# A change to a kernel

A Trainium2 kernel in Tile. Each change is traced through the code before it is run; then its result is given, and at the end why.

## The inputs

From the reference program:

~~~python
kernel_name = 'mk_decoder_preln_d2_seqx_r8_7d9336'
~~~

The reference program's inputs, by name, type and shape:

~~~text
x: float32 [4, 256, 256]
itok_BxS_13_99985: int32 [4, 256]
ctx_2048: float32 [4, 256, 256]
L0_attn_w_qkv: float32 [256, 768]
L0_attn_w_out: float32 [256, 256]
L0_attn_decay_param: float32 [16]
L0_ffn_W_up: float32 [1024, 256]
L0_ffn_b_up: float32 [1024]
L0_ffn_W_down: float32 [128, 1024]
L0_ffn_b_down: float32 [128]
L0_ffn_W_q: float32 [1024, 128]
L0_ffn_keys: float32 [8, 45, 2, 64]
L0_ffn_down_embed: float32 [2048, 128]
L0_ffn_up_embed: float32 [2048, 256]
L1_attn_conv_w: float32 [3, 256, 192]
L1_attn_conv_b: float32 [192]
L1_attn_wq: float32 [64, 8, 64]
L1_attn_bq: float32 [8, 64]
L1_attn_wk: float32 [64, 8, 64]
L1_attn_bk: float32 [8, 64]
L1_attn_wv: float32 [64, 8, 64]
L1_attn_bv: float32 [8, 64]
L1_attn_wo: float32 [8, 64, 64]
L1_attn_bo: float32 [64]
L1_attn_proj_w: float32 [64, 256]
L1_attn_proj_b: float32 [256]
L1_xattn_Wq: float32 [256, 256]
L1_xattn_bq: float32 [256]
L1_xattn_Wkv: float32 [256, 512]
L1_xattn_bkv: float32 [512]
L1_xattn_Wp: float32 [256, 256]
L1_xattn_bp: float32 [256]
L1_ffn_gate_w: float32 [16, 256]
L1_ffn_bias: float32 [16]
L1_ffn_shared_w1: float32 [176, 256]
L1_ffn_shared_w3: float32 [176, 256]
L1_ffn_shared_w2: float32 [256, 176]
L1_ffn_w1: float32 [16, 176, 256]
L1_ffn_w3: float32 [16, 176, 256]
L1_ffn_w2: float32 [16, 256, 176]
~~~

## The kernel

This version passes the check below. Parts that the changes do not touch are left out, as marked.

~~~python
import math
from contextlib import ExitStack
from types import SimpleNamespace
import numpy as np
import concourse.bass as bass
import concourse.tile as tile
from concourse import mybir
from concourse.masks import make_identity
F32 = mybir.dt.float32
BF16 = mybir.dt.bfloat16
I32 = mybir.dt.int32
U32 = mybir.dt.uint32
U8 = mybir.dt.uint8
AF = mybir.ActivationFunctionType
ALU = mybir.AluOpType
AX = mybir.AxisListType
PSUM = bass.MemoryType.PSUM
P = 128
D = 256
NT = 8
T = NT * P
NB = 4
EPS = 1e-5
ROUND = 12582912.0
VOCAB, NTE = 12500, 4
PH, PK, NKEY, PD = 8, 8, 45, 128
PM, PN = 64, 32
PQ = 16
AH, AW, ABLK = 8, 64, 16
XH, XD, UN = 16, 16, 6
NE, EI = 16, 176
GROUPS = ((0, 1, 2, 3, 4, 5), (6, 7))
NG, GMAX = len(GROUPS), 6
NSL = [2 * len(g) + NE - 1 for g in GROUPS]
MOST = (16, 11)
NQ = 8
EH = EI - P
N = T // NB
def bc(ap, axis, n):
    shape = list(ap.shape)
    shape.insert(axis, n)
    return ap.unsqueeze(axis).to_broadcast(shape)
class Clock:
    HOP = 0.15
    def __init__(self, nc):
        self.free = dict.fromkeys(("tensor", "scalar", "vector", "gpsimd", "sync"), 0.0)
        self.t = self.end = 0.0
        self.last = None
        for name in self.free:
            setattr(self, name, self._Engine(self, name, getattr(nc, name)))
    class _Engine:
        def __init__(self, clock, name, engine):
            self.clock, self.name, self.engine = clock, name, engine
        def __getattr__(self, op):
            emit = getattr(self.engine, op)
            def timed(*args, **kw):
                out = args[0] if args else kw["out"]
                self.clock.note(self.name, op, out, args, kw)
                return emit(*args, **kw)
            return timed
    def note(self, engine, op, out, args, kw):
        if engine == "sync":
            return
        n = math.prod(out.shape[1:])
        src = args[1] if len(args) > 1 and hasattr(args[1], "shape") else kw.get("in_", out)
        late = 0.0
        if engine == "tensor":
            held, moved = (args[1], args[2]) if op == "matmul" else (args[1], args[1])
            turns = 1 if moved.dtype != F32 else 4 if op == "matmul" else 2
            m = math.prod(held.shape[1:])
            cost = max(turns * n, turns * m if turns > 1 else 60) / 2100.0
            if m <= 64:
                cost *= 0.5
            late = 0.2
        elif engine == "scalar":
            cost = 0.2 + n * 0.00083 + (0.2 if "accum_out" in kw else 0)
        elif op == "indirect_dma_start":
            cost = 1.25
        elif engine == "gpsimd":
            cost = 0.3 + n * (0.0022 if op == "tensor_tensor" else 0.0008 if op == "memset" else 0.0012)
        elif op in ("max", "max_index", "tensor_reduce"):
            src = args[1] if op != "max_index" else args[2]
            cost = 0.15 + 0.00104 * math.prod(src.shape[1:]) + (0.09 if op == "max_index" else 0)
        elif op == "reciprocal":
            cost = 0.1 + 0.0064 * n
        elif op == "tensor_tensor_scan":
            cost = 0.16 + 0.0022 * n
        else:
            quick = op in ("tensor_scalar", "tensor_copy") and src.space != PSUM
            cost = 0.15 + (0.00054 if quick else 0.00104) * n
        self.cost = cost
        if self.last not in (None, engine):
            self.t = self.end + self.HOP
        start = max(self.free[engine], self.t)
        self.free[engine] = start + cost
        self.end = max(self.end, start + cost + late)
        self.last = engine
    def when(self, engine):
        return min(self.free["scalar"], self.free["vector"]) if engine == "either" else self.free[engine]
    def leave(self, out, src, scale=None, bias=None):
        n = math.prod(out.shape[1:])
        now = max(self.t, self.end)
        if max(now, self.free["scalar"]) + 0.2 + n * 0.00083 <= max(now, self.free["vector"]) + 0.15 + n * 0.00104:
            if scale is None and bias is None:
                self.scalar.copy(out, src)
            else:
                func = AF.Copy if bias is None else AF.Identity
                self.scalar.activation(out, src, func, **{k: v for k, v in (("scale", scale), ("bias", bias)) if v is not None})
        elif scale is None and bias is None:
            self.vector.tensor_copy(out, src)
        else:
            v, op = (scale, ALU.mult) if bias is None else (bias, ALU.add)
            self.vector.tensor_scalar(out, src, v, None, op)
    def weave(self, streams):
        live = self.live = list(streams)
        while live:
            able = []
            for s in live:
                t = s.t
                engine, wait = s.wait
                if wait is not None:
                    at = wait()
                    if at is None:
                        continue
                    t = max(t, at)
                able.append((max(t, self.when(engine)), t, s))
            _, t, s = min(able, key=lambda x: (x[0] - x[2].lead, x[2].rank, x[1]))
            self.now = s
            self.t = self.end = t
            self.last = None
            try:
                s.wait = next(s.gen)
            except StopIteration:
                live.remove(s)
                s.done = self.end
            s.t = self.end + self.HOP
    def fork(self, *gens):
        made = [Stream(g, (self.now.lead, self.now.rank), self.end + self.HOP) for g in gens]
        self.live.extend(made)
        yield "vector", lambda: max(s.done for s in made) if all(s.done is not None for s in made) else None
    def begin(self, gen):
        self.live.append(Stream(gen, (self.now.lead, self.now.rank), self.end + self.HOP))
        yield "gpsimd", None
class Stream:
    def __init__(self, gen, order=(0.0, 5), start=0.0):
        (self.lead, self.rank), self.gen, self.t, self.done = order, gen, start, None
        self.wait = "vector", None
class Banks:
    def __init__(self, clock, items):
        self.clock, self.free, self.held, self.leaving = clock, {i: 0.0 for i in items}, {}, set()
    def ready(self, n=1):
        return lambda: None if len(self.free) < n else sorted(self.free.values())[n - 1]
    def take(self, shape, dtype=F32):
        while not self.free:
            yield "tensor", self.ready()
        item = min(self.free, key=self.free.get)
        self.clock.t = max(self.clock.t, self.free.pop(item))
        pool, tag = item
        t = pool.tile(shape, dtype, name=tag.rstrip("0123456789"), tag=tag)
        self.held[id(t)] = item, t
        return t
    def several(self, n, shape, dtype=F32):
        while len(self.free) < n:
            yield "tensor", self.ready(n)
        made = []
        for _ in range(n):
            made.append((yield from self.take(shape, dtype)))
        return made
    def give(self, t):
        item, _ = self.held.pop(id(t))
        if item in self.leaving:
            self.leaving.remove(item)
        else:
            self.free[item] = self.clock.end
    def leave(self, items):
        self.leaving = {i for i in items if i not in self.free}
        for i in items:
            self.free.pop(i, None)
class Sets:
    def __init__(self, clock, n):
        self.clock, self.free = clock, dict.fromkeys(range(n), 0.0)
    def take(self):
        while not self.free:
            yield "tensor", lambda: min(self.free.values()) if self.free else None
        k = min(self.free, key=self.free.get)
        self.clock.t = max(self.clock.t, self.free.pop(k))
        return k
    def give(self, k):
        self.free[k] = self.clock.end
def decoder(ctx, tc, a, out):
    nc = tc.nc
    ck = Clock(nc)
    te_, ve_, se_, ge_ = ck.tensor, ck.vector, ck.scalar, ck.gpsimd
    base = ctx.enter_context(tc.tile_pool(name="base", bufs=1))
    dram = ctx.enter_context(tc.tile_pool(name="dram", bufs=1, space=bass.MemoryType.DRAM))
    front_ctx = ctx.enter_context(ExitStack())
    keep_ctx = ctx.enter_context(ExitStack())
    attend_ctx = ctx.enter_context(ExitStack())
    work_ctx = ctx.enter_context(ExitStack())
    late_ctx = ctx.enter_context(ExitStack())
    unit_ctx = ctx.enter_context(ExitStack())
    fin_ctx = ctx.enter_context(ExitStack())
    held_ctx = ctx.enter_context(ExitStack())
    A = SimpleNamespace(turned=None, scored=None, folded=None, cleared=[], spare=[], planned={}, mapped={}, loaded=None)
    wa = front_ctx.enter_context(tc.tile_pool(name="wa", bufs=1, side="right"))
    def load(pool, name, shape, view=None, dtype=F32):
        s = pool.tile(shape, dtype, name="w_" + name, tag="w_" + name)
        nc.sync.dma_start(s, a[name] if view is None else view)
        return s
    def rows(name):
        return a[name].rearrange("(k p) n -> p k n", p=P)
    xt = [base.tile([P, D], F32, name=f"x{t}", tag=f"x{t}") for t in range(NT)]
    def load_x(b):
        for t in (2 * b, 2 * b + 1):
            nc.sync.dma_start(xt[t], a["x"][t * P:(t + 1) * P, :])
    load_x(0)
    w_qkv = load(wa, "w_qkv", [P, 2, 3 * D], rows("w_qkv"))
    decay_in = load(wa, "decay", [P, 2])
    load_x(1)
    w_out = load(wa, "w_out", [P, 2, D], rows("w_out"))
    tok = load(wa, "tok", [P, NT], dtype=I32)
# ... lines 222 to 224 left out
    kvw = kv_ctx.enter_context(tc.tile_pool(name="kvw", bufs=1))
# ... lines 226 to 236 left out
    ident = base.tile([P, P], F32, name="ident", tag="ident")
    make_identity(nc, ident)
    identb = base.tile([P, P], BF16, name="identb", tag="identb")
    make_identity(nc, identb)
    iota16 = base.tile([P, NE], F32, name="iota16", tag="iota16")
    nc.gpsimd.iota(iota16, pattern=[[1, NE]], base=0, channel_multiplier=0,
                   allow_small_or_imprecise_dtypes=True)
    headones = wa.tile([P, P // XD, XD], F32, name="headones", tag="headones")
# ... lines 245 to 249 left out
    lower = base.tile([P, P], BF16, name="lower", tag="lower")
# ... lines 251 to 253 left out
    ones = base.tile([P, P], BF16, name="ones", tag="ones")
    nc.gpsimd.memset(ones, 1.0)
    iotat = base.tile([P, max(NSL)], F32, name="iotat", tag="iotat")
    nc.gpsimd.iota(iotat, pattern=[[1, max(NSL)]], base=0, channel_multiplier=0,
                   allow_small_or_imprecise_dtypes=True)
    iotar = base.tile([P, P], BF16, name="iotar", tag="iotar")
    nc.gpsimd.iota(iotar, pattern=[[1, P]], base=0, channel_multiplier=0, allow_small_or_imprecise_dtypes=True)
    rown = base.tile([P, 1], F32, name="rown", tag="rown")
    nc.gpsimd.iota(rown, pattern=[[0, 1]], base=0, channel_multiplier=1, allow_small_or_imprecise_dtypes=True)
    tilen = base.tile([P, GMAX * 2], F32, name="tilen", tag="tilen")
    nc.gpsimd.iota(tilen, pattern=[[1, GMAX], [0, 2]], base=0, channel_multiplier=0,
                   allow_small_or_imprecise_dtypes=True)
    sv = base.tile([P, 2], F32, name="sv", tag="sv")
    mhalf = base.tile([P, 2], F32, name="mhalf", tag="mhalf")
    nc.vector.memset(mhalf, -0.5)
    row64 = base.tile([P, 1], F32, name="row64", tag="row64")
    nc.vector.tensor_copy(row64, rown)
    nc.vector.tensor_scalar(row64[PM:P], row64[PM:P], float(PM), None, ALU.subtract)
    iotam = base.tile([P, PM], F32, name="iotam", tag="iotam")
    nc.gpsimd.iota(iotam, pattern=[[1, PM]], base=0, channel_multiplier=0, allow_small_or_imprecise_dtypes=True)
    fr = front_ctx.enter_context(tc.tile_pool(name="fr", bufs=1, side="right"))
    psum_ctx = ctx.enter_context(ExitStack())
    score_ctx = ctx.enter_context(ExitStack())
    psp = psum_ctx.enter_context(tc.tile_pool(name="psp", bufs=1, space=PSUM))
    bank_ctx = ctx.enter_context(ExitStack())
    psf = bank_ctx.enter_context(tc.tile_pool(name="psf", bufs=1, space=PSUM))
    kept, passed = [(psp, f"f{i}") for i in range(3)], [(psf, f"f{i}") for i in range(3, 7)]
    bank = Banks(ck, kept + passed)
    both = psp.tile([P, 2, D], F32, name="accs", tag="accs")
    accs = [both[:, i] for i in range(2)]
    nc.vector.memset(both, 0.0)
    def layernorm_T(pool, sfx, bank, tiles, dst, col0=0, store=None):
        fine = sfx[0] in "lr"
        n = len(tiles)
        mv = pool.tile([P, n, 2], F32, name="ln_mv", tag="ln_mv" + sfx)
        for i, t in enumerate(tiles):
            st = pool.tile([P, 6], F32, name="ln_st", tag="ln_st" + sfx, bufs=2)
# ... lines 291 to 294 left out
        ve = pool.tile([P, n], F32, name="ln_ve", tag="ln_ve" + sfx)
        ve_.tensor_scalar(ve, mv[:, :, 1], EPS, None, ALU.add)
        rstd = pool.tile([P, n], F32, name="ln_rstd", tag="ln_rstd" + sfx)
        ge_.tensor_tensor(rstd, ve, mhalf[:, 0:n], ALU.pow)
        yield "vector", None
        nmr = pool.tile([P, n], F32, name="ln_nmr", tag="ln_nmr" + sfx)
# ... lines 301 to 303 left out
        for i, t in enumerate(tiles):
            xn = pool.tile([P, D], F32, name="ln_xn", tag="ln_xn" + sfx, bufs=2)
# ... lines 306 to 320 left out
    dec = wa.tile([P, 2], F32, name="dec", tag="dec")
# ... lines 322 to 324 left out
    tokf = wa.tile([P, NT], F32, name="tokf", tag="tokf")
    nc.vector.tensor_copy(tokf, tok)
    ge = wa.tile([P, NTE + 1, NT], F32, name="ge", tag="ge")
# ... lines 328 to 331 left out
    emask = wa.tile([P, NTE, NT], F32, name="emask", tag="emask")
    nc.vector.tensor_tensor(emask, ge[:, 0:NTE, :], ge[:, 1:NTE + 1, :], ALU.subtract)
    nc.vector.tensor_scalar(emask, emask, 0.5, None, ALU.mult)
    M = SimpleNamespace(at=None)
    rowsT, mdram, picked, known, hTs_, hready, dense_, added = {}, {}, {}, {}, {}, {}, {}, {}
    fronts_left = [NB]
    def front(b):
        tiles = (2 * b, 2 * b + 1)
        o_ = str(b % 2)
        def t2(shape, name):
            return fr.tile(shape, F32, name=name, tag="f2" + o_, bufs=6)
        def own(shape, dtype, name, bufs=1):
            return fr.tile(shape, dtype, name=name, tag=name + o_, bufs=bufs)
        def brief(shape, dtype, name):
            return fr.tile(shape, dtype, name=name, tag=name)
# ... lines 347 to 455 left out
        hT = hTs_[b] = M.pool.tile([P, N], F32, name="hT", tag="hT", bufs=2)
# ... lines 457 to 485 left out
        def choose(i, t):
# ... lines 487 to 527 left out
            mdram[t] = dram.tile([P, PH * PK], U8, name=f"mdram{t}", tag=f"mdram{t}")
# ... lines 529 to 548 left out
        rowsT[b] = M.pool.tile([P, 3, 2, 64], F32, name="rowsT", tag="rowsT", bufs=2)
        se_.copy(rowsT[b], tq)
        bank.give(tq)
        known[b] = ck.end
        fronts_left[0] -= 1
        yield "vector", None
    summed, wide, chosen, drawn = {}, {}, {}, set()
    halves = (slice(0, 64), slice(64, 128))
    def tables():
        yield "vector", lambda: kv_done[0] if kv_done else None
        kv_ctx.close()
        M.pool = mix_ctx.enter_context(tc.tile_pool(name="mix", bufs=1))
        M.dt = load(M.pool, "dt", [P, PN, PM])
        M.ut = M.pool.tile([P, PN // 2, D], F32, name="w_ut", tag="w_ut")
# ... lines 563 to 565 left out
        M.zt = M.pool.tile([P, 64, 2, PN], F32, name="zt", tag="zt")
        M.parts = M.pool.tile([P, PQ, 2, 2, PN], F32, name="parts", tag="parts")
# ... lines 568 to 571 left out
        M.at = ck.end
# ... lines 573 to 592 left out
    def mixing(k, step):
        def fetch(j):
            b, c = j // 4, j % 4
            idx = M.pool.tile([P, 2 * PQ, PH * PK], U8, name="idx", tag=f"idx{k}")
            for i in range(2):
                src = mdram[2 * b + i][c * 32:(c + 1) * 32, :].rearrange("(o t) k -> o (t k)", o=1)
                nc.sync.dma_start(idx[halves[i]].rearrange("p t k -> p (t k)"), src.to_broadcast([64, 32 * PH * PK]))
            return idx, ck.end + 3.0
        held = None
        for j in range(k, NB * 4, step):
            b, c = j // 4, j % 4
            yield "vector", lambda: known.get(b)
            idx, landed = held or fetch(j)
            rT = rowsT[b][:, :, :, c * PQ:(c + 1) * PQ]
            turned = rT.rearrange("p j i q -> p j q i")
            jj = M.pool.tile([P, PQ, 2, PN], F32, name="jj", tag=f"jj{k}")
            ve_.tensor_tensor(jj, bc(bc(iotam[:, :PN], 1, 2), 1, PQ), bc(turned[:, 1], 3, PN), ALU.is_equal)
            yield "vector", None
            ways = []
            for i in range(2):
                aa = M.pool.tile([P, PQ, PM], F32, name="aa", tag=f"aa{k}{i}")
# ... lines 614 to 619 left out
            for h in range(2):
                for u in range(2):
                    (ge_ if h else ve_).tensor_scalar(ats[h][:, u], ix[:, h, u], row64, None, ALU.is_equal)
                yield "tensor", None
            held = fetch(j + step) if (j + step) // 4 in known else None
            sp = yield from bank.several(2, [P, PQ // 2, 2, PN])
            w = M.pool.tile([P, PQ, 2], F32, name="wq", tag=f"wq{k}")
# ... lines 627 to 636 left out
            for h in range(2):
# ... lines 638 to 640 left out
                bank.give(sp[h])
            ve_.tensor_tensor(w, w, turned[:, 2], ALU.mult)
            yield "scalar", None
            th = M.pool.tile([P, PQ, 2], F32, name="tq", tag=f"tq{k}")
# ... lines 645 to 653 left out
            if ("w", b) not in wide:
                wide["w", b] = M.pool.tile([P, 2, PN // 2, P], F32, name="ww", tag="ww")
# ... lines 656 to 675 left out
    def blend():
        for b in range(NB):
# ... lines 678 to 685 left out
            for i in range(2):
                t = 2 * b + i
                ve_.tensor_tensor(xt[t], acc[i], xt[t], ALU.add)
                bank.give(acc[i])
                added[t] = ck.end
            yield "vector", None
    def quantise(pool, src, scale, tag, k=0):
        v = src.rearrange("p i (h d) -> p (i h) d", d=XD)
        s = (pool if tag == "k" else A.keep).tile([P, 2 * XH], F32, name="qs_" + tag, tag=f"qs_{tag}{k}", bufs=2)
# ... lines 695 to 698 left out
        r = pool.tile([P, 2 * XH], F32, name="qr", tag=f"qr{k}")
# ... lines 700 to 711 left out
    KV = SimpleNamespace()
    kv_done = []
    def keys_values():
        fr = kvw
        vi = kvw.tile([P, NT, D], BF16, name="vi", tag="vi")
        KV.kdram = dram.tile([P, 8, T], BF16, name="kdram", tag="kdram")
        KV.vdram = dram.tile([P, NT, D], BF16, name="vdram", tag="vdram")
        k3 = fr.tile([P, 2 * XH, 4, XD], BF16, name="k3", tag="k3")
        nc.gpsimd.memset(k3, 0.0)
        for b in range(NB):
# ... lines 722 to 727 left out
            k1 = fr.tile([P, 2, D], F32, name="k1", tag="k1")
# ... lines 729 to 742 left out
            kb = fr.tile([P, 8, N], BF16, name="kb", tag="kb", bufs=2)
# ... lines 744 to 752 left out
        for c in range(2):
            v1 = fr.tile([P, T], F32, name="v1", tag="v1")
# ... lines 755 to 765 left out
            rv = fr.tile([P, 1], F32, name="rv", tag="rv", bufs=2)
# ... lines 767 to 770 left out
            vb = fr.tile([P, T], BF16, name="vb", tag="vb")
# ... lines 772 to 783 left out
    def turn():
        yield "vector", lambda: None if fronts_left[0] else max(known.values())
        front_ctx.close()
        A.keep = keep_ctx.enter_context(tc.tile_pool(name="keep", bufs=1, side="right"))
        wb = attend_ctx.enter_context(tc.tile_pool(name="wb", bufs=1, side="right"))
        A.conv_w = load(wb, "conv_w", [P, 2, 3 * 192], rows("conv_w"))
        A.conv_bqk = load(wb, "conv_bqk", [P, 1])
        A.conv_bv = load(wb, "conv_bv", [AW, 1])
        A.wqk = load(wb, "wqk", [P, 2, AH * AW])
        A.bq = load(wb, "bq", [P, 4])
        A.bk = load(wb, "bk", [P, 4])
        A.bq8 = wb.tile([P, 4], F32, name="bq8", tag="bq8")
        A.wo = load(wb, "wo", [P, 4, AW], rows("wo"))
        A.wvo = wb.tile([P, AH, AW], F32, name="wvo", tag="wvo")
        A.bo = load(wb, "bo", [AW, 1])
        A.proj_w = load(wb, "proj_w", [P, D])
        A.wq = load(wb, "wq", [P, 2, D], rows("wq"))
        A.bq_b = load(wb, "bxq", [P, D], a["bxq"].to_broadcast([P, D]))
        cmask = wb.tile([P, P // ABLK, ABLK], F32, name="cmask", tag="cmask")
# ... lines 803 to 807 left out
        A.mask = wb.tile([P, 2, ABLK], F32, name="mask", tag="mask")
# ... lines 809 to 812 left out
        A.work = work_ctx.enter_context(tc.tile_pool(name="work", bufs=1, side="right"))
        A.turned, A.L = [None, None], []
        def stream_memory(pool, k):
            L = SimpleNamespace(k=k, pool=pool)
            L.vT = pool.tile([P, N], F32, name="vT", tag=f"vT{k}")
            L.xp = pool.tile([P, 2, N + 2], F32, name="xp", tag=f"xp{k}")
            L.mT = [pool.tile([P, P], F32, name="mT", tag=f"mT{k}{i}") for i in range(2)]
            L.qh = pool.tile([P, 2, 4, N], F32, name="qh", tag=f"qh{k}")
# ... lines 821 to 825 left out
            A.L.append(L)
            A.turned[k] = ck.end
        A.pT = [A.work.tile([P, AH, P], F32, name="pT", tag=f"pT{i}") for i in range(2)]
        nc.sync.dma_start(A.pT[1], a["wvT"])
        stream_memory(A.work, 0)
        yield "gpsimd", None
        A.q3 = A.work.tile([P, 2 * XH, 4, XD], BF16, name="q3", tag="q3")
        ge_.memset(A.q3.rearrange("p h j d -> p (h j d)").bitcast(F32), 0.0)
        A.sets, A.turns = Sets(ck, 2), Sets(ck, 1)
# ... lines 835 to 843 left out
        A.folded = ck.end
        yield "gpsimd", None
        stream_memory(A.work, 1)
        yield "vector", lambda: added.get(NT - 1)
        bank.leave(passed)
        yield "vector", lambda: None if bank.leaving else ck.end
        bank_ctx.close()
        mix_ctx.close()
        A.ps = score_ctx.enter_context(tc.tile_pool(name="ps", bufs=1, space=PSUM))
        A.sc = Banks(ck, [(A.ps, "sc0"), (A.ps, "sc1")])
        wd = late_ctx.enter_context(tc.tile_pool(name="wd", bufs=1))
        A.rt = late_ctx.enter_context(tc.tile_pool(name="rt", bufs=1))
        A.re = late_ctx.enter_context(tc.tile_pool(name="re", bufs=1))
        A.late = unit_ctx.enter_context(tc.tile_pool(name="late", bufs=1))
        KV.kT = A.late.tile([P, 8, T], BF16, name="kT", tag="kT")
        KV.vi = A.late.tile([P, NT, D], BF16, name="vi", tag="vi")
# ... lines 860 to 863 left out
        A.qT = [A.late.tile([P, 2, 8, P], BF16, name="qT", tag=f"qT{i}") for i in range(NQ)]
        A.wp = load(wd, "wp", [P, 2, D], rows("wp"))
        A.bp_b = load(wd, "bp", [P, D], a["bp"].to_broadcast([P, D]))
        A.gate = load(wd, "gate", [P, 2, NE], rows("gate"))
        A.gbias = load(wd, "gbias", [P, NE], a["gbias"].to_broadcast([P, NE]))
        A.s13 = load(wd, "s13", [P, 2, 2 * EI], rows("s13"))
        A.s2a = load(wd, "s2a", [P, D])
        A.s2b = load(wd, "s2b", [P, D])
        A.junk = wd.tile([P, T], BF16, name="junk", tag="junk")
        A.oh = wd.tile([P, NT, 2, NE], F32, name="oh6", tag="oh6")
        A.top = wd.tile([P, NT, 2], F32, name="top", tag="top")
        A.hT = wd.tile([P, 2, P], F32, name="hT6", tag="hT6")
        ge_.memset(A.hT, 0.0)
        A.gsel = wd.tile([P, NT, 2], F32, name="gsel", tag="gsel")
        A.rank = wd.tile([P, NT, NE], F32, name="rank", tag="rank")
        A.took = wd.tile([P, NT, NE], BF16, name="took", tag="took")
        A.prior = wd.tile([P, NG, GMAX + 1, NE], BF16, name="prior", tag="prior")
        ge_.memset(A.prior[:, :, 0, :], 0.0)
        A.one16 = wd.tile([P, NE], F32, name="one16", tag="one16")
        ge_.memset(A.one16, 1.0)
        zero = wd.tile([P, D], F32, name="zero", tag="zero")
        ge_.memset(zero, 0.0)
        for g, y in enumerate(ys):
            nc.sync.dma_start(y[MOST[g] * P:, :].rearrange("(n p) d -> p n d", p=P), bc(zero, 1, NSL[g] + 1 - MOST[g]))
        A.slot, A.smap, A.te, A.count = ([wd.tile([P, n[g]], I32, name=name, tag=f"{name}{g}") for g in range(NG)]
                                         for name, n in (("slot", [2 * len(g) for g in GROUPS]), ("smap", NSL),
                                                         ("te", NSL), ("count", [1] * NG)))
        A.scored = ck.end
        for q in A.qT:
            yield "gpsimd", None
            ge_.memset(q.rearrange("p o c q -> p (o c q)").bitcast(F32), 0.0)
            A.cleared.append(ck.end)
        yield "tensor", lambda: max(qready.values()) if len(qready) == NT and len(A.spare) == NB else None
        work_ctx.close()
        attend_ctx.close()
        we = held_ctx.enter_context(tc.tile_pool(name="we", bufs=1, side="right"))
        A.w13 = we.tile([P, NE, 2, 2 * EI], F32, name="w13", tag="w13")
        A.w2a = we.tile([P, NE, D], F32, name="w_w2a", tag="w_w2a")
        A.w2b = we.tile([EH, NE, D], F32, name="w_w2b", tag="w_w2b")
# ... lines 903 to 905 left out
        A.loaded = ck.end + 30.0
        yield "vector", None
    qready, nunits, crossed = {}, dict.fromkeys(range(NT), 0), {}
    QT, SQ, NSQ, DSQ, SUMS = {}, {}, {}, {}, {}
    def local_attention(b, L):
        tiles = (2 * b, 2 * b + 1)
# ... lines 912 to 921 left out
        qk = work.tile([P, N], F32, name="qk", tag=f"qk{L.k}")
# ... lines 923 to 927 left out
        kh = work.tile([P, 4, N], F32, name="kh", tag=f"kh{L.k}")
# ... lines 929 to 947 left out
        def within(i, t):
# ... lines 949 to 954 left out
            vo = A.work.tile([P, AH, AW], F32, name="vo", tag=f"vo{own}")
# ... lines 956 to 965 left out
            pr = A.work.tile([P, AH, 32], F32, name="pr", tag=f"pr{own}")
            ve_.tensor_tensor(pr, psc, bc(A.mask.rearrange("p g j -> p (g j)"), 1, AH), ALU.add)
            bank.give(psc)
            nm = A.work.tile([P, AH], F32, name="nm", tag=f"nm{own}")
# ... lines 970 to 975 left out
            sm = A.work.tile([P, AH], F32, name="sm", tag=f"sm{own}")
# ... lines 977 to 1005 left out
        q1 = work.tile([P, 2, D], F32, name="q1", tag=f"q1{L.k}")
# ... lines 1007 to 1011 left out
        nsq = A.keep.tile([P, 2 * XH], F32, name="nsq", tag=f"nsq{L.k}", bufs=2)
        ve_.tensor_scalar(nsq, sq, -1.0, None, ALU.mult)
        dsq = A.keep.tile([P, 2 * XH], F32, name="dsq", tag=f"dsq{L.k}", bufs=2)
# ... lines 1015 to 1018 left out
        for i, t in enumerate(tiles):
            yield "tensor", lambda: (summed.get(("x", t - NQ)) if t >= NQ else A.cleared[t] if t < len(A.cleared) else None)
            tp = yield from bank.take([P, 8, P], BF16)
            for c in range(8):
# ... lines 1023 to 1029 left out
            SUMS[t] = A.late.tile([P, XH], F32, name="sums", tag="sums", bufs=NT)
            qready[t] = ck.end
            yield "vector", None
        A.turns.give(own)
        A.spare.append(b)
    def locals_(k):
        for b in range(k, NB, 2):
            yield "vector", lambda: (None if A.turned is None or A.turned[k] is None or 2 * b + 1 not in added
                                     else max(A.turned[k], added[2 * b + 1]))
            yield from local_attention(b, A.L[k])
    def units(k, n):
        work = A.late
        for j in range(k, NT * XH, n):
            t, h = j // XH, j % XH
            yield "tensor", lambda: qready.get(t)
            o, c = h % 2, h // 2
            psc = yield from A.sc.take([P, T])
# ... lines 1047 to 1050 left out
            nb = work.tile([P, 1], F32, name="nb", tag=f"nb{k}")
# ... lines 1052 to 1054 left out
            e = work.tile([P, T], U8, name="e", tag=f"e{k}")
# ... lines 1056 to 1066 left out
            qqT = work.tile([P, 8, P], BF16, name="qqT", tag=f"qqT{k}")
# ... lines 1068 to 1075 left out
    def cross_out():
        yield "vector", lambda: A.scored
        work = A.rt
        for t in range(NT):
            yield "vector", lambda: qready.get(t)
            ve_.tensor_tensor(xt[t], xt[t], A.bp_b, ALU.add)
            yield "vector", lambda: summed.get(("x", t))
            ve_.reciprocal(SUMS[t], SUMS[t])
            ao = work.tile([P, D], F32, name="ao", tag="ao")
            ve_.tensor_tensor(ao.rearrange("p (h d) -> p h d", d=XD),
                              accs[t % 2].rearrange("p (h d) -> p h d", d=XD), bc(SUMS[t], 2, XD), ALU.mult)
            if t + 2 < NT:
                ve_.memset(accs[t % 2], 0.0)
            summed["o", t] = ck.end
            yield "tensor", None
            tpo = yield from bank.take([P, 2, P])
            for c in range(2):
                te_.transpose(tpo[:, c, :], ao[:, c * P:(c + 1) * P], ident)
            yield "scalar", None
            aoT = work.tile([P, 2, P], F32, name="aoT", tag="aoT")
            for c in range(2):
                ck.leave(aoT[:, c, :], tpo[:, c, :], scale=sv[:, c:c + 1])
                yield "either", None
            bank.give(tpo)
            yield "tensor", None
            po = yield from bank.take([P, D])
            for c in range(2):
                te_.matmul(po, aoT[:, c, :], A.wp[:, c, :], start=(c == 0), stop=(c == 1))
            yield "vector", None
            ve_.tensor_tensor(xt[t], po, xt[t], ALU.add)
            bank.give(po)
            crossed[t] = ck.end
    xs = [dram.tile([len(ts) * P, D], F32, name="xs", tag=f"xs{g}") for g, ts in enumerate(GROUPS)]
    ys = [dram.tile([(n + 1) * P, D], F32, name="ys", tag=f"ys{g}") for g, n in enumerate(NSL)]
    where = {t: (g, i) for g, ts in enumerate(GROUPS) for i, t in enumerate(ts)}
    ready, doing, shared_ = {}, {}, set()
    def route(t):
        g, at = where[t]
        work, oh, gsel, rank, took, prior = A.rt, A.oh[:, t], A.gsel[:, t], A.rank, A.took, A.prior[:, g]
        xnT = work.tile([P, 2, P], F32, name="xnT6", tag="xnT6", bufs=2)
# ... lines 1116 to 1120 left out
        sg = work.tile([P, NE], F32, name="sg", tag="sg", bufs=2)
# ... lines 1122 to 1126 left out
        rt = work.tile([P, NE], F32, name="rt", tag="rt")
        ve_.tensor_tensor(rt, sg, A.gbias, ALU.add)
        m8 = work.tile([P, 8], F32, name="m8", tag="m8")
        ve_.max(m8, rt)
        i8 = work.tile([P, 8], U32, name="i8", tag="i8")
# ... lines 1132 to 1144 left out
    def shared():
        for t in range(NT):
            yield "vector", lambda: ready[t][2] if t in ready else None
            work, oh, gs = A.rt, A.oh[:, t], A.gsel[:, t]
            xnT, sg, _ = ready[t]
            sw = work.tile([P, 2, NE], F32, name="sw", tag="sw")
            ve_.tensor_tensor(sw, bc(iota16, 1, 2), bc(A.top[:, t], 2, NE), ALU.is_equal)
            ve_.tensor_tensor(sw, sw, bc(sg, 1, 2), ALU.mult)
            ve_.tensor_reduce(gs, sw, AX.X, ALU.add)
            ws = work.tile([P, 1], F32, name="ws", tag="ws")
            ve_.tensor_tensor(ws, gs[:, 0:1], gs[:, 1:2], ALU.add)
            ve_.reciprocal(ws, ws)
            ve_.tensor_scalar(gs, gs, ws, None, ALU.mult)
            yield "tensor", None
            ph = yield from bank.take([P, 2, EI])
            for k in range(2):
                te_.matmul(ph.rearrange("p j n -> p (j n)"), xnT[:, k, :], A.s13[:, k, :], start=(k == 0), stop=(k == 1))
            doing[t] = ck.end
            yield "scalar", None
            hd = work.tile([P, EI], F32, name="hd6", tag="hd6")
            se_.activation(hd, ph[:, 0, :], AF.Tanh, scale=0.5)
            yield "vector", None
            ve_.scalar_tensor_tensor(hd, hd, 1.0, ph[:, 0, :], ALU.add, ALU.mult)
            ve_.tensor_tensor(hd, hd, ph[:, 1, :], ALU.mult)
            bank.give(ph)
            yield "tensor", None
            tp = yield from bank.take([P, 2, P])
            te_.transpose(tp[:, 0, :], hd[:, 0:P], ident)
            te_.transpose(tp[0:EH, 1, :], hd[:, P:EI], ident)
            yield "scalar", None
            hT = A.hT
            se_.copy(hT[:, 0], tp[:, 0])
            se_.copy(hT[0:EH, 1], tp[0:EH, 1])
            bank.give(tp)
            yield "tensor", None
            py = yield from bank.take([P, D])
            te_.matmul(py, hT[:, 0, :], A.s2a, start=True, stop=False)
            te_.matmul(py, hT[:, 1, :], A.s2b, start=False, stop=True)
            yield "vector", None
            ve_.scalar_tensor_tensor(xt[t], py, 0.5, xt[t], ALU.mult, ALU.add)
            bank.give(py)
            shared_.add(t)
            yield "vector", None
    def routes():
        for t in range(NT):
            yield "vector", lambda: None if t not in crossed or t > 1 and t - 2 not in doing else max(
                crossed[t], doing.get(t - 2, 0.0))
            yield from route(t)
            if t == GROUPS[where[t][0]][-1]:
                yield from plan(where[t][0])
    def plan(g):
        work, most, nsl, n = A.rt, MOST[g], NSL[g], len(GROUPS[g])
        tiles = slice(GROUPS[g][0], GROUPS[g][-1] + 1)
        pcn = yield from bank.take([P, NE])
        te_.matmul(pcn, ones, A.prior[:, g, n, :], start=True, stop=True)
        yield "vector", None
        nti = work.tile([P, NE], I32, name="nti", tag="nti")
# ... lines 1202 to 1204 left out
        ntf = work.tile([P, NE], F32, name="ntf", tag="ntf")
        ve_.tensor_copy(ntf, nti)
        last = work.tile([P, NE], F32, name="last", tag="last")
        ve_.tensor_tensor_scan(last, A.one16, ntf, 0.0, ALU.mult, ALU.add)
        base_ = work.tile([P, NE], F32, name="base_", tag="base_")
# ... lines 1210 to 1216 left out
        slotf = work.tile([P, n * 2], F32, name="slotf", tag=f"slotf{n}")
        ve_.tensor_reduce(slotf, oh.rearrange("p t j e -> p (t j) e"), AX.X, ALU.add)
        slot = A.slot[g]
        ve_.tensor_copy(slot, slotf)
        yield "vector", None
        place = work.tile([P, 2, n * 2], I32, name="place", tag=f"place{n}")
        ve_.tensor_scalar(place[:, 0, :], slot, P - 1, None, ALU.bitwise_and)
        ve_.tensor_scalar(place[:, 1, :], slot, 7, None, ALU.logical_shift_right)
        placef = work.tile([P, 2, n * 2], F32, name="placef", tag=f"placef{n}")
        ve_.tensor_copy(placef, place)
        ident_ = work.tile([P, n * 2, 2, nsl], BF16, name="ident_", tag=f"ident_{n}")
# ... lines 1228 to 1232 left out
        for tj in range(n * 2):
            ohs = work.tile([P, P], BF16, name="ohs", tag="ohs", bufs=4)
# ... lines 1235 to 1238 left out
        part0 = work.tile([P, nsl], F32, name="part0", tag=f"part{n}")
# ... lines 1240 to 1243 left out
        A.mapped[g] = ck.end
        yield "vector", None
        past = work.tile([P, nsl, NE], F32, name="past", tag=f"past{n}")
        ve_.tensor_tensor(past, bc(iotat[:, :nsl], 2, NE), bc(last, 1, nsl), ALU.is_ge)
        tef = work.tile([P, nsl], F32, name="tef", tag=f"tef{n}")
        ve_.tensor_reduce(tef, past, AX.X, ALU.add)
        ve_.tensor_scalar(A.te[g], tef, float(NE - 1), None, ALU.min)
        A.planned[g] = ck.end
        yield "vector", None
        ve_.tensor_scalar(A.count[g], last[:, NE - 1:NE], float(most), 0.0, ALU.subtract, ALU.max)
        if g:
            ve_.tensor_tensor(A.count[g], A.count[g - 1], A.count[g], ALU.max)
        yield "vector", None
    stored, left = {}, [MOST[g] for g in range(NG)]
    def expert_of(g, i):
        return nc.values_load(A.te[g][0:1, i:i + 1], engines=[mybir.EngineType.PE], min_val=0, max_val=NE - 1,
                              skip_runtime_bounds_check_because="a count, limited to the last expert above")
    def fetch_rows(g, i, xr):
        ge_.indirect_dma_start(out=xr, out_offset=None, in_=xs[g],
                               in_offset=bass.IndirectOffsetOnAxis(ap=A.smap[g][:, i:i + 1], axis=0))
    def routed(g, i, work, k, xr, landed):
        yield "tensor", lambda: None if g not in A.planned else max(A.planned[g], A.loaded, landed)
        tp = yield from bank.take([P, 2, P])
        for c in range(2):
            te_.transpose(tp[:, c, :], xr[:, c * P:(c + 1) * P], ident)
        yield "either", None
        xrT = work.tile([P, 2, P], F32, name="xrT", tag=f"xrT{k}")
        ck.leave(xrT, tp)
        bank.give(tp)
        yield "tensor", None
        e = expert_of(g, i)
        ph = yield from bank.take([P, 2, EI])
        for c in range(2):
            te_.matmul(ph.rearrange("p j n -> p (j n)"), xrT[:, c, :], A.w13[:, bass.ds(e, 1), c, :],
                       start=(c == 0), stop=(c == 1))
        yield "scalar", None
        hd = work.tile([P, EI], F32, name="rhd", tag=f"rhd{k}")
        se_.activation(hd, ph[:, 0, :], AF.Tanh, scale=0.5)
        yield "vector", None
        ve_.scalar_tensor_tensor(hd, hd, 1.0, ph[:, 0, :], ALU.add, ALU.mult)
        ve_.tensor_tensor(hd, hd, ph[:, 1, :], ALU.mult)
        bank.give(ph)
        yield "tensor", None
        tp = yield from bank.take([P, 2, P])
        te_.transpose(tp[:, 0, :], hd[:, 0:P], ident)
        te_.transpose(tp[0:EH, 1, :], hd[:, P:EI], ident)
        yield "either", None
        hT = work.tile([P, 2, P], F32, name="rhT", tag=f"rhT{k}")
        ck.leave(hT[:, 0, :], tp[:, 0, :])
        ck.leave(hT[0:EH, 1, :], tp[0:EH, 1, :])
        bank.give(tp)
        yield "tensor", None
        py = yield from bank.take([P, D])
        te_.matmul(py, hT[:, 0, :], A.w2a[:, bass.ds(e, 1), :], start=True, stop=False)
        te_.matmul(py, hT[0:EH, 1, :], A.w2b[:, bass.ds(e, 1), :], start=False, stop=True)
        yield "either", None
        yr = work.tile([P, D], F32, name="ryr", tag=f"ryr{k}")
        ck.leave(yr, py, scale=0.5)
        bank.give(py)
        nc.sync.dma_start(ys[g][i * P:(i + 1) * P, :], yr)
        left[g] -= 1
        if left[g] == 0:
            stored[g] = ck.end + 3.0
    def beside(k, n):
        for g in range(NG - 1):
            yield "gpsimd", lambda: None if g not in A.mapped or A.loaded is None else A.mapped[g]
            for i in range(k, MOST[g], n):
                yield "gpsimd", None
                xr = A.re.tile([P, D], F32, name="xr", tag=f"xr{k}")
                fetch_rows(g, i, xr)
                yield from routed(g, i, A.re, k, xr, ck.end + 3.0)
    def ending():
        g = NG - 1
        yield "gpsimd", lambda: summed.get(("o", NT - 1))
        unit_ctx.close()
        A.fin = fin_ctx.enter_context(tc.tile_pool(name="fin", bufs=1))
        score_ctx.close()
        pse = psum_ctx.enter_context(tc.tile_pool(name="pse", bufs=1, space=PSUM))
        for i in range(4):
            bank.free[pse, f"f{3 + i}"] = ck.end
        yield "gpsimd", lambda: A.mapped.get(g)
        for i in range(MOST[g]):
            xr = A.fin.tile([P, D], F32, name="xr", tag=f"xre{i}")
            fetch_rows(g, i, xr)
            yield from ck.begin(routed(g, i, A.fin, f"e{i % 4}", xr, ck.end + 3.0))
    def gather(g, t, j, work, tag, slot):
        yg = work.tile([P, D], F32, name="yg", tag=tag)
        ge_.indirect_dma_start(out=yg, out_offset=None, in_=ys[g],
                               in_offset=bass.IndirectOffsetOnAxis(ap=slot[:, 2 * t + j:2 * t + j + 1], axis=0))
        return yg
    def combine():
        for g, ts in enumerate(GROUPS):
            yield "gpsimd", lambda: stored.get(g)
            yield "gpsimd", lambda: None if any(t not in shared_ for t in ts) or g == NG - 2 and NG - 1 not in A.mapped else 0.0
            work, held = (A.re, []) if g < NG - 1 else (A.fin, [])
            for i, t in enumerate(ts):
                for j in range(2):
                    held.append((t, j, gather(g, i, j, work, f"yg{i % 2}{j}", A.slot[g]), ck.end + 3.0))
                    yield "gpsimd", None
                if i % 2 or t == ts[-1]:
                    for t_, j, yg, landed in held:
                        yield "vector", lambda: landed
                        ve_.scalar_tensor_tensor(xt[t_], yg, A.gsel[:, t_, j:j + 1], xt[t_], ALU.mult, ALU.add)
                        if j:
                            nc.sync.dma_start(out[t_ * P:(t_ + 1) * P, :], xt[t_])
                    held = []
                    yield "gpsimd", None
    def chain(*gens):
        for g in gens:
            yield from g
    def follow(b):
        if b >= 2:
            yield "vector", lambda: known.get(b - 2)
        yield from front(b)
    def after_turn(gen, *args):
        yield "vector", lambda: A.scored
        yield from gen(*args)
    with tc.manual_schedule(engines={mybir.EngineType.PE, mybir.EngineType.Activation, mybir.EngineType.DVE, mybir.EngineType.Pool}):
        lead = dict(front=(1.85, 0.2, 0.22, 0.3), begin=(0.0, 5.0, 10.0, 80.0), keys=1.2, dense=0.85,
                    blend=-0.82, mixing=(0.6, 0.53), local=(0.7, 0.6), units=0.66, out=0.43, shared=0.72,
                    route=0.66, ending=0.7, combine=0.0, routed=0.71, turn=0.99)
        rank = dict(front=(0, 9, 2, 4), keys=7, dense=1, blend=8, mixing=(5, 8), local=(7, 7), units=3,
                    out=0, routed=3, shared=0, route=8, turn=6, ending=2, combine=9)
        one = lambda k, i=None: (lead[k], rank[k]) if i is None else (lead[k][i], rank[k][i])
        ck.weave([*[Stream(follow(b), one("front", b), lead["begin"][b]) for b in range(NB)],
                  Stream(keys_values(), one("keys")), Stream(dense(), one("dense")), Stream(blend(), one("blend")),
                  *[Stream(mixing(k, 2), one("mixing", k)) for k in range(2)],
                  Stream(tables(), one("turn")), Stream(turn(), one("turn")),
                  *[Stream(locals_(k), one("local", k)) for k in range(2)],
                  *[Stream(after_turn(units, k, UN), one("units")) for k in range(UN)],
                  Stream(cross_out(), one("out")), Stream(routes(), one("route")), Stream(shared(), one("shared")),
                  *[Stream(beside(k, 2), one("routed")) for k in range(2)],
                  Stream(ending(), one("ending")), Stream(combine(), one("combine"))])
    fin_ctx.close()
    psum_ctx.close()
    extra = nc.values_load(A.count[NG - 1][0:1, 0:1], min_val=0, max_val=max(NSL),
                           skip_runtime_bounds_check_because="what a sum of tile counts has over its static part")
    work = ctx.enter_context(tc.tile_pool(name="work_c", bufs=2))
    ps = ctx.enter_context(tc.tile_pool(name="ps_c", bufs=2, space=PSUM))
    with tc.If(extra > 0, preferred_fallthrough_block=False):
        for g, ts in enumerate(GROUPS):
            for i in range(MOST[g], NSL[g]):
                e = expert_of(g, i)
                xr = work.tile([P, D], F32, name="xr", tag="xr")
                nc.gpsimd.indirect_dma_start(out=xr, out_offset=None, in_=xs[g],
                                             in_offset=bass.IndirectOffsetOnAxis(ap=A.smap[g][:, i:i + 1], axis=0))
                tp = ps.tile([P, 2, P], F32, name="tp", tag="tp")
                for c in range(2):
                    nc.tensor.transpose(tp[:, c, :], xr[:, c * P:(c + 1) * P], ident)
                xrT = work.tile([P, 2, P], F32, name="xrT", tag="xrT")
                nc.vector.tensor_copy(xrT, tp)
                ph = ps.tile([P, 2, EI], F32, name="ph", tag="ph")
                for c in range(2):
                    nc.tensor.matmul(ph.rearrange("p j n -> p (j n)"), xrT[:, c, :], A.w13[:, bass.ds(e, 1), c, :],
                                     start=(c == 0), stop=(c == 1))
                hd = work.tile([P, EI], F32, name="hd", tag="hd")
                nc.scalar.activation(hd, ph[:, 0, :], AF.Tanh, scale=0.5)
                nc.vector.scalar_tensor_tensor(hd, hd, 1.0, ph[:, 0, :], ALU.add, ALU.mult)
                nc.vector.tensor_tensor(hd, hd, ph[:, 1, :], ALU.mult)
                tp = ps.tile([P, 2, P], F32, name="tp", tag="tp")
                nc.tensor.transpose(tp[:, 0, :], hd[:, 0:P], ident)
                nc.tensor.transpose(tp[0:EH, 1, :], hd[:, P:EI], ident)
                hT = work.tile([P, 2, P], F32, name="hT", tag="hT")
                nc.scalar.copy(hT[:, 0, :], tp[:, 0, :])
                nc.vector.tensor_copy(hT[0:EH, 1, :], tp[0:EH, 1, :])
                py = ps.tile([P, D], F32, name="py", tag="py")
                nc.tensor.matmul(py, hT[:, 0, :], A.w2a[:, bass.ds(e, 1), :], start=True, stop=False)
                nc.tensor.matmul(py, hT[0:EH, 1, :], A.w2b[:, bass.ds(e, 1), :], start=False, stop=True)
                yr = work.tile([P, D], F32, name="yr", tag="yr")
                nc.scalar.mul(yr, py, 0.5)
                nc.sync.dma_start(ys[g][i * P:(i + 1) * P, :], yr)
            n = 2 * len(ts)
            later = work.tile([P, 2, n], F32, name="later", tag="later")
            nc.vector.tensor_scalar(later[:, 0], A.slot[g], float(MOST[g] * P), None, ALU.is_ge)
            nc.vector.tensor_scalar(later[:, 1], A.slot[g], float(NSL[g] * P), None, ALU.subtract)
            nc.vector.tensor_tensor(later[:, 0], later[:, 0], later[:, 1], ALU.mult)
            late = work.tile([P, n], I32, name="late", tag="late")
            nc.vector.tensor_scalar(late, later[:, 0], float(NSL[g] * P), None, ALU.add)
            for i, t in enumerate(ts):
                for j in range(2):
                    yg = work.tile([P, D], F32, name="yg", tag="yg")
                    nc.gpsimd.indirect_dma_start(
                        out=yg, out_offset=None, in_=ys[g],
                        in_offset=bass.IndirectOffsetOnAxis(ap=late[:, 2 * i + j:2 * i + j + 1], axis=0))
                    nc.vector.scalar_tensor_tensor(xt[t], yg, A.gsel[:, t, j:j + 1], xt[t], ALU.mult, ALU.add)
                nc.sync.dma_start(out[t * P:(t + 1) * P, :], xt[t])
def layout(i):
    f = {k: np.asarray(v) for k, v in i.items()}
    cols = lambda v, n: v.reshape(n, -1).T
    r = {}
    r["x"] = f["x"].reshape(T, D)
    r["tok"] = cols(f["itok_BxS_13_99985"].reshape(-1), NT)
    r["ctxT"] = f["ctx_2048"].reshape(T, D).T
    r["w_qkv"] = f["L0_attn_w_qkv"]
    r["w_out"] = f["L0_attn_w_out"]
    r["decay"] = cols(np.repeat(f["L0_attn_decay_param"], D // 16), 2)
    r["w_up"] = f["L0_ffn_W_up"].T
    r["b_up"] = cols(f["L0_ffn_b_up"], 8)
    r["w_down"] = f["L0_ffn_W_down"].T
    r["b_down"] = f["L0_ffn_b_down"].reshape(PD, 1)
    r["w_q"] = f["L0_ffn_W_q"].T
    keys = np.zeros((P, 8, 2 * NKEY), f["L0_ffn_keys"].dtype)
    for c in range(8):
        for o in range(2):
            keys[o * 64:(o + 1) * 64, c, o * NKEY:(o + 1) * NKEY] = \
                f["L0_ffn_keys"][2 * (c % 4) + o, :, c // 4, :].T
    r["keys"] = keys
    r["dt"] = f["L0_ffn_down_embed"].reshape(PM, PN, PD).transpose(2, 1, 0)
    r["ut"] = f["L0_ffn_up_embed"]
    r["conv_w"] = f["L1_attn_conv_w"].transpose(1, 0, 2).reshape(D, 3 * 192)
    r["conv_bqk"] = f["L1_attn_conv_b"][:128].reshape(P, 1)
    r["conv_bv"] = f["L1_attn_conv_b"][128:].reshape(AW, 1)
# ... lines 1456 to 1483 left out
    r["s2a"], r["s2b"] = s2[0:P], below(s2[P:EI])
    return {k: np.ascontiguousarray(v) for k, v in r.items()}
def build(arrays):
    import concourse.bacc as bacc
    nc = bacc.Bacc("TRN2", target_bir_lowering=False, num_devices=1)
    a = {k: nc.dram_tensor(f"in_{k}", v.shape, mybir.dt.from_np(v.dtype), kind="ExternalInput").ap()
         for k, v in arrays.items()}
    out = nc.dram_tensor("out_0", (T, D), F32, kind="ExternalOutput").ap()
    with tile.TileContext(nc) as tc, ExitStack() as ctx:
        decoder(ctx, tc, a, out)
    return nc
def kernel(**inputs):
    from concourse.bass_utils import run_bass_kernel_spmd as run
    arrays = layout(inputs)
    nc = build(arrays)
    r = run(nc, [{f"in_{k}": v for k, v in arrays.items()}], core_ids=[0])
    return r.results[0]["out_0"].reshape(NB, T // NB, D)
~~~

## The check

Each version is built for the chip and then run in the instruction-level simulator with its race detector on. The run must end, and the outputs must be finite and agree with the reference within bounds. A version can fail by a data race, a semaphore race, a deadlock, NaN or inf, wrong values, a read of memory that it has not written, or a refusal by the build. The simulator fills memory that was never written with NaN and refuses most reads of bytes that still belong to an earlier tile. Tile gives a tile its slot at its first write; tiles of one tag take their slots in the order in which the code first writes them, while other ready work may be reordered; a deadlock over slots is found when the kernel is built.

## Change 1, to the kernel above

~~~diff
--- before.py
+++ after.py
@@ -29,10 +29,10 @@
 AH, AW, ABLK = 8, 64, 16
 XH, XD, UN = 16, 16, 6
 NE, EI = 16, 176
-GROUPS = ((0, 1, 2, 3, 4, 5), (6, 7))
-NG, GMAX = len(GROUPS), 6
+GROUPS = ((0, 1, 2, 3, 4), (5, 6, 7))
+NG, GMAX = len(GROUPS), 5
 NSL = [2 * len(g) + NE - 1 for g in GROUPS]
-MOST = (16, 11)
+MOST = (15, 12)
 NQ = 8
 EH = EI - P
 N = T // NB
@@ -1374,6 +1374,7 @@
                   Stream(cross_out(), one("out")), Stream(routes(), one("route")), Stream(shared(), one("shared")),
                   *[Stream(beside(k, 2), one("routed")) for k in range(2)],
                   Stream(ending(), one("ending")), Stream(combine(), one("combine"))])
+    print("EV", "known",[round(known[b]) for b in range(4)],"T1",[round(x) for x in A.turned], "T2",round(A.scored), "q",[round(v) for k,v in sorted(qready.items())], "c",[round(v) for k,v in sorted(crossed.items())], "added",[round(added[t]) for t in range(8)], "planned", A.planned)
     fin_ctx.close()
     psum_ctx.close()
     extra = nc.values_load(A.count[NG - 1][0:1, 0:1], min_val=0, max_val=max(NSL),
~~~

### Trace

**1. The hunks.**
- `GROUPS` goes from a 6+2 split to 5+3, and `GMAX` from 6 to 5. This touches `NSL`, `where`, `xs`, `ys`, `tilen`, `A.prior`, `A.slot`, `A.smap`, `A.te`, `iotat`, and the tags `slotf{n}`, `place{n}`, `placef{n}`, `ident_{n}`, `part{n}`, `past{n}` and `tef{n}`.
- `MOST` goes from (16, 11) to (15, 12). This touches the zero fill of `ys`, `left`, the loops of `beside` and `ending`, the tags `xre{i}`, `A.count`, the `tc.If` range and the threshold of `later`.
- A Python `print` is added after `ck.weave`. It emits no instruction.

**2. Does the print raise at build time?** `known` holds keys 0..3 because the fronts finish. `A.turned` has both entries set by `stream_memory(A.work, 0)` and `stream_memory(A.work, 1)`. `A.scored` is a number. `added[t]` is set for t = 0..7 in `blend`. All streams have ended when `weave` returns, so each `round` gets a float.

**3. Shapes.** `NSL` = [2·5+15, 2·3+15] = [25, 21], previously [27, 19]. `iotat` is `max(NSL)` = 25 wide, and `iotat[:, :nsl]` needs 25 and 21. `A.prior` has `GMAX + 1` = 6 rows, and `A.prior[:, g, n, :]` reads row 5 and row 3. `tilen` has 10 columns against n·2 = 10 and 6. `ident_` spans n·2·2·nsl. If the omitted matmul output is 2·nsl columns, that is at most 50 fp32, inside one bank. The tags for n=5 and n=3 stay distinct.

**4. Is NSL still an upper bound on slot tiles?** A group has 2·n·128 assignments over 16 experts. The sum of ceil(c/128) is at most 2n+15, which is the `NSL` formula, so the bound follows the new lengths. `values_load` uses `max_val=max(NSL)` = 25, and the excess over `MOST` is at most 10.

**5. Are all rows of `ys` that get gathered written first?** The zero fill `y[MOST[g] * P:, :]` covers tiles 15..25 (11 = 25+1−15) and tiles 12..21 (10 = 21+1−12). Both match the `bc` count.
- `beside(0,2)` runs i = 0, 2, …, 14 and `beside(1,2)` runs i = 1, …, 13. That is 15 trips, so `left[0]` reaches 0.
- `ending` runs i = 0..11, so `left[1]` reaches 0.
- A slot at or beyond `MOST·P` gathers zero in `combine`.
- In the `If`, `late` equals the slot when it is ≥ `MOST·P`. Otherwise it equals `NSL·P`, the zero tile.
- `A.count` takes the maximum over both groups, so an overflow in either group enters the branch.

**6. Does an odd group length break `combine`?** Take ts = (0..4).
- i=0 gathers into `yg00` and `yg01`, and i=1 into `yg10` and `yg11`, then flushes on `i % 2`. Trips i=2 and i=3 do the same.
- i=4 gathers into `yg00` and `yg01` and flushes on `t == ts[-1]`.
- For (5,6,7), i=0 and i=1 flush at t=6, and i=2 flushes at t=7.

No tag is taken again before the code emits its reader. `gather` indexes `slot[:, 2*i+j]`, at most column 9 of 10 and column 5 of 6. Each tile is stored once, at j=1.

**7. Do the Python waits form a cycle?** `routes` calls `plan(0)` after t=4 and `plan(1)` after t=7. `beside` waits on `A.mapped[0]` and `A.loaded`. `combine` for g=0 waits until `NG - 1` is in `A.mapped`. None of these feeds `routes`, whose waits are `crossed` and `doing[t-2]`. Group 0's experts start earlier and compete for the three kept banks while units run. Each `routed` step gives its bank back before taking the next, so none holds one bank while waiting for another.

**8. Slot order in `ending`.** The tags are `e{i % 4}`, and trips 0..11 run as concurrent streams with one slot per tag. Trip 11 joins trips 3 and 7 on `e3`. Nothing printed limits the live streams to four.

Could trip i+4 write `xrT` before trip i's matmul is emitted? Under `manual_schedule`, that emission order could give a slot deadlock at build. For example, the copy into `xrT` of i+4 waits on the reader of i, and that reader may need a bank held behind it. The streams start 1.25 apart, because each `fetch_rows` costs that much on gpsimd, so i and i+4 are about 5 apart. A tile's life from write to read is roughly 1 to 2. The ordering key prefers the earlier stream on ties. The gap can shrink if all streams wait on `A.planned` or `A.loaded`, but fetches start only at `A.mapped`, just before `A.planned`. This stays a possibility and is not shown to happen.

**9. Space.** `xre11` adds 1 KiB per partition to `fin`, which opens after `unit_ctx.close()` frees `kT` (16 KiB), `vi` (4 KiB) and `qT` (32 KiB). In `rt`, `ident_` goes from (24·27 + 8·19)·2 = 1600 bytes to (20·25 + 12·21)·2 = 1504 bytes. `past` goes from 46 to 46 rows of 16.

**10. Unseen lines.** The bodies of `route` and `plan` that write `xs`, `prior`, `rank` and `smap` are left out. The printed parts use `g`, `at`, `n` and `nsl` throughout.

**11. Weighing.** The printed lines show no certain fault. The possible faults are a slot deadlock from the retimed weave (step 8) and a literal 6 in omitted lines. The riskiest new access is the lone last tile in `combine`, which `if i % 2 or t == ts[-1]` closes. The forecast is a pass.

Verdict before the run: it passes the check (chance of passing: 80 in 100).

### Result

The version deadlocked.

~~~text
DeadlockException: Deadlock detected!
Tile xrT_9903 (needed by I-9904, InstTensorCopy from kernel.py::59) is waiting for a slot of tag 'xrTe2' of pool 'fin' (bufs=1); all of that tag's slots are held by xrT_9859.
If the tiles on a line above must be live at the same time, raise bufs= for their tag or give some of them another tag.
  line 1499, in kernel: nc = build(arrays)
  line 1493, in build: with tile.TileContext(nc) as tc, ExitStack() as ctx:
~~~

## Trying a fix

Step 8 found it: `xrTe2` in `fin` is shared by trips 2, 6 and 10 of `ending`. Copy I-9904 needs the slot for xrT_9903 while an earlier trip's xrT_9859 still holds it. Each concurrent trip needs its own tags; `rhd`, `rhT` and `ryr` share the slip.

~~~diff
--- before.py
+++ after.py
@@ -1326,5 +1326,5 @@
             xr = A.fin.tile([P, D], F32, name="xr", tag=f"xre{i}")
             fetch_rows(g, i, xr)
-            yield from ck.begin(routed(g, i, A.fin, f"e{i % 4}", xr, ck.end + 3.0))
+            yield from ck.begin(routed(g, i, A.fin, f"e{i}", xr, ck.end + 3.0))
     def gather(g, t, j, work, tag, slot):
         yg = work.tile([P, D], F32, name="yg", tag=tag)
~~~

No two trips of `ending` now share a working tag. Twelve sets of 3776 bytes, twelve `xre` tiles and four `yg` tiles make 61696 bytes per partition. The closed `late` pool held at least 71680 bytes in `kT`, `vi`, `qT`, `e` and `qqT`, so `fin` should fit. The remaining risk is a second ordering fault or a literal in left-out lines that the deadlock hid. A pass is likely. Chance of passing: 84 in 100.

The patched version passed the check.

The run confirms that separate tags per trip remove the deadlock and that `fin` fits; it was not run on a chip. It does not show whether `rhd` and `rhT` needed separating too. The try was wrong to say that `ryr` shares the slip: `ck.leave(yr, py, scale=0.5)` and the store that reads `yr` are emitted with no `yield` between them, so no other trip's write can be emitted between the two. The patch cures the fault for the check and gives up no overlap and no part of the change. Its price is eight more sets, 30208 bytes per partition. No other printed place needs the mend.

## Why change 1 failed

By the check's rules, a tile takes its slot at its first write, in code order; under `manual_schedule`, a write emitted before the holder's last read can therefore wait on work queued behind it. The `yield "tensor", None` and `bank.take` between `ck.leave(xrT, tp)` and its matmuls allow that order. The passing kernel has the same lines, also with three trips on one tag; only the weave's timing protected it, and the regrouping moved that timing.

On a chip. The build stops while the instructions are being ordered, so no program exists and nothing reaches a chip.

The trace in hindsight. Step 8 found the mechanism and discounted it on two unchecked claims.

"A tile's life from write to read is roughly 1 to 2" ignores queueing. By `Clock.note`, one trip costs the tensor engine 0.24 (transposes) + 1.34 (2·1408/2100) + 0.18 + 0.98 (2·1024/2100) = 2.74, while trips arrive at least 1.40 apart. Step 8's 1.25 leaves out the `HOP` of 0.15 that `weave` adds after each step of `ending`, so i and i+4 are at least 5.6 apart. At that spacing the backlog still grows about 1.3 per trip and can use up the gap.

"The ordering key prefers the earlier stream on ties" holds only when the ready times are equal too. With equal lead and rank, and both streams waiting for the same busy engine, the key falls to `x[1]`, the stream's ready time. A newer trip waiting at its first transposes can hold a smaller time than an older trip that has just copied `xrT`.

Step 8 also singled out trip 11 on `e3`; the message names another of the four tags. Step 11 then called `combine` the riskiest access. The feared literal 6 did not show: the patched version keeps the 5+3 split and passes.

To carry over. When a change retimes a hand-woven schedule, find every tag that more live streams can take at once than it has `bufs`, and look for a line that emits the holder's last read before the next write. If only estimated spacing separates them, compare the busiest engine's cost per trip with the arrival interval.
